# A change to a kernel

A Trainium2 kernel in raw Bass. Each change is traced through the code before it is run; then its result is given, and at the end why.

## The kernel

This version passes the check below. Parts that the changes do not touch are left out, as marked.

~~~python
from contextlib import ExitStack
import concourse.bass as bass
from concourse import mybir
ALU = mybir.AluOpType
ACT = mybir.ActivationFunctionType
AX = mybir.AxisListType.X
F32 = mybir.dt.float32
F32R = mybir.dt.float32r
BF16 = mybir.dt.bfloat16
U32 = mybir.dt.uint32
P = 128
HALF = 512
# ... lines 13 to 18 left out
def wait(eng, sem, value):
    if isinstance(value, int) and value <= 0:
        return
    eng.wait_ge(sem, value)
def flamingo_gated_layer(nc, x, ctx, mask, g_xattn, g_ffn, Wq, bq, Wk, bk, Wv, bv, W2, scale, scale1, out):
    B, C, T = x.shape
    S = ctx.shape[2]
    HEADS, D = 16, C // 16
    CB = C // P
    QH = P // D
    QUADS = C // P
    NQ = B * QUADS
    SJ = S // P
    TH = T // HALF
    TC = HALF // P
    KC = T // P
    INV_SQRT_D = 1.0 / float(D) ** 0.5
# ... lines 36 to 43 stand in the diff
    kx_scr = nc.dram_tensor("kx_scr", [2, B, QUADS, S], F32, kind="Internal").ap()
    tm_scr = nc.dram_tensor("tm_scr", [B, QUADS, T], F32, kind="Internal").ap()
    ctxs = ExitStack()
    with ctxs:
        def sem(name, stack=ctxs):
            return stack.enter_context(nc.semaphore(name))
        def sb(name, shape, dt, stack=ctxs):
            return stack.enter_context(nc.sbuf_tensor(name, shape, dt))
# ... lines 52 to 55 left out
        ones = sb("ones", [P, D], F32)
        neg_half = sb("neg_half", [P, CB], F32)
        w2q = sb("w2q", [P, KC, T], BF16)
# ... lines 59 to 63 left out
        def f8_step(step, y, big, q, isnan):
# ... lines 65 to 70 left out
            if step == 3:
                return nc.vector.tensor_tensor(q, y, big, ALU.subtract)
# ... lines 73 to 75 left out
        with ExitStack() as st:
            w_names = ("k", "v", "q")
            w_hi = {w: sb(f"w_hi_{w}", [P, CB, C], F32R, st) for w in w_names}
            w_lo = {w: sb(f"w_lo_{w}", [P, CB, C], F32R, st) for w in w_names}
            bias_q = sb("bias_q", [P, CB], F32, st)
            bias_k = sb("bias_k", [P, CB], F32, st)
            bias_v = sb("bias_v", [P, C], F32, st)
            sm_cols = sb("sm_cols", [P, B * SJ], F32, st)
            bank = [pb(f"bank{i}", [P, HALF], F32, st) for i in range(8)]
            with ExitStack() as su:
                w_nat = sb("w_nat", [P, 3, CB, C], F32, su)
                m_nat = sb("m_nat", [B * SJ, P], F32, su)
                m_rows = sb("m_rows", [B, T], F32, su)
                qx = sb("qx", [B, 2, T], F32R, su)
                kx = sb("kx", [B, 2, S], F32R, su)
# ... lines 91 to 99 left out
                hi_done = sem("hi_done", su)
                lo_done = sem("lo_done", su)
# ... lines 102 to 106 left out
                with nc.Block() as block:
                    @block.sync
                    def _(sp):
# ... lines 110 to 114 left out
                        for r in range(2):
                            for q in range(QUADS):
                                sp.dma_start(qx_scr[r, :, q, :], qx[:, r, :].bitcast(F32)).then_inc(stored, 16)
                                sp.dma_start(kx_scr[r, :, q, :], kx[:, r, :].bitcast(F32)).then_inc(stored, 16)
                        for q in range(QUADS):
                            sp.dma_start(tm_scr[:, q, :], m_rows[:, :]).then_inc(stored, 16)
                        wait(sp, stored, 16 * 5 * QUADS)
# ... lines 122 to 130 left out
                    def _(act):
                        act.dma_start(bias_k[:, :], bk.rearrange("(a p) -> p a", p=P), allow_slow_non_contiguous=True).then_inc(bias_loaded, 16)
                        act.dma_start(bias_q[:, :], bq.rearrange("(a p) -> p a", p=P), allow_slow_non_contiguous=True).then_inc(bias_loaded, 16)
                        act.dma_start(bias_v[:, :], bv.partition_broadcast(P)).then_inc(bias_loaded, 16)
                        for n, g in enumerate((g_xattn, g_ffn, scale, scale1)):
                            act.dma_start(gl[:, n:n + 1], g.partition_broadcast(P)).then_inc(gates_loaded, 16)
                        wait(act, gates_loaded, 64)
                        act.activation(gt[:, 0:2], gl[:, 0:2], ACT.Tanh).then_inc(tanh_done, 1)
                        for n, w in enumerate(w_names):
                            for cb in range(CB):
                                i = n * CB + cb
                                wait(act, w_turned, i + 1)
                                act.activation(w_hi[w][:, cb], bank[i % 6][:, :], ACT.Copy).then_inc(hi_done, 1)
                        wait(act, bias_loaded, 48)
                    @block.tensor
                    def _(pe):
                        wait(pe, ident_done, 2)
                        for n in range(3):
                            wait(pe, w_loaded[n], 16)
                            for cb in range(CB):
                                i = n * CB + cb
                                wait(pe, lo_done, i - 5)
# ... lines 153 to 157 left out
                        nc.tensor.transpose(bank[7][:, 0:B * SJ], m_nat[:, :], ident_f[0:B * SJ, 0:B * SJ]).then_inc(m_turned, 1)
                    @block.vector
                    def _(dve):
# ... lines 161 to 168 left out
                        for n, w in enumerate(w_names):
                            for cb in range(CB):
                                i = n * CB + cb
                                wait(dve, hi_done, i + 1)
                                nc.vector.tensor_tensor(w_lo[w][:, cb], bank[i % 6][:, :], w_hi[w][:, cb].bitcast(F32),
                                                        ALU.subtract).then_inc(lo_done, 1)
                        wait(dve, m_turned, 1)
                        chain(nc.vector.tensor_copy(sm_cols[:, :], bank[7][:, 0:B * SJ]))
                        chain(nc.vector.tensor_scalar(qx[:, 0, :], m_rows[:, :], -NEG_Q, None, ALU.mult))
                        nc.vector.tensor_scalar(qx[:, 1, :], m_rows[:, :], 1.0, NEG_Q, ALU.subtract, ALU.mult).then_inc(extra_done, 1)
                        nc.vector.tensor_scalar(kx[:, 0, :], m_rows[:, :], 1.0, -NEG_K, ALU.subtract, ALU.mult).then_inc(extra_done, 1)
# ... lines 180 to 187 left out
            with ExitStack() as pr:
                c_raw = sb("c_raw", [P, CB, S], F32, pr)
                x_raw = sb("x_raw", [P, CB, T], F32, pr)
                c_hi = sb("c_hi", [P, CB, S], F32R, pr)
                c_lo = sb("c_lo", [P, CB, S], F32R, pr)
                xn = x_raw
                x_hi = sb("x_hi", [P, CB, T], F32R, pr)
                x_lo = sb("x_lo", [P, CB, T], F32R, pr)
                m_b = sb("m_b", [P, T], F32, pr)
                m_bs = sb("m_bs", [P, T], F32, pr)
                stats = sb("stats", [P, CB, 2, 6], F32, pr)
                mv = sb("mv", [P, CB, 2], F32, pr)
                sm_now = sb("sm_now", [P, SJ], F32, pr)
                credit = sb("credit", [P, 1], F32, pr)
                W2B = KC // B
                w2f = sb("w2f", [P, W2B, T], F32, pr)
                w2big = sb("w2big", [P, T], F32, pr)
                w2nan = sb("w2nan", [P, T], BF16, pr)
                w2_loaded = sem("w2_loaded", pr)
                w2_chain = sem("w2_chain", pr)
                w2_done = sem("w2_done", pr)
                ve = sb("ve", [P, CB], F32, pr)
# ... lines 210 to 215 stand in the diff
                chi_done = sem("chi_done", pr)
                clo_done = sem("clo_done", pr)
                xhi_done = sem("xhi_done", pr)
                xlo_done = sem("xlo_done", pr)
                xn_done = sem("xn_done", pr)
                stats_done = sem("stats_done", pr)
                ve_done = sem("ve_done", pr)
                rstd_done = sem("rstd_done", pr)
                sm_set = sem("sm_set", pr)
                mbs_done = sem("mbs_done", pr)
# ... lines 226 to 232 stand in the diff
                G = 2 * GK + GV
                def run(eng, batch):
                    batch(0, True)
                    if B > 2:
                        with eng.Fori(1, B - 1) as b:
                            batch(b, True)
                    batch(B - 1, False)
                with nc.Block() as block:
                    @block.gpsimd
                    def _(pool):
# ... lines 243 to 248 stand in the diff
                        def batch(b, more):
# ... lines 250 to 269 stand in the diff
                            wait(act, clo_done, b * CB)
                            for cb in range(CB):
                                act.dma_start(c_raw[:, cb], ctx[b, cb * P:(cb + 1) * P, :]).then_inc(c_loaded[cb], 16)
                        def load_x(b):
                            wait(act, xlo_done, b * CB)
                            for cb in range(CB):
                                act.dma_start(x_raw[:, cb], x[b, cb * P:(cb + 1) * P, :]).then_inc(x_loaded[cb], 16)
                        def load_w2(b):
                            wait(act, w2_done, b)
                            act.dma_start(w2f[:, :, :], W2[bass.ds(b * (W2B * P), W2B * P), :].rearrange("(a p) n -> p a n", p=P)).then_inc(w2_loaded, 16)
                        def split_ctx(b):
                            wait(act, group_done, b * G - GK)
# ... lines 282 to 287 stand in the diff
                            wait(act, group_done, b * G)
# ... lines 289 to 294 stand in the diff
                                nc.scalar.activation(stage[:, g % STG], stage[:, g % STG], ACT.Copy,
                                                     scale=sm_now[:, j:j + 1]).then_inc(v_masked, 1)
                            if more:
# ... lines 298 to 303 stand in the diff
                        split_ctx(0)
                        run(act, batch)
                    @block.tensor
                    def _(pe):
                        def batch(b, more):
                            for g in range(G):
                                ready, hi, lo = (clo_done, c_hi, c_lo) if g < GK + GV else (xlo_done, x_hi, x_lo)
                                wait(pe, evacuated, b * G + g + 1 - NB)
                                acc = bank[g % NB][:, :]
                                for cb in range(CB):
                                    if g in (0, GK + GV):
                                        wait(pe, ready, b * CB + cb + 1)
                                    if GK <= g < GK + GV:
                                        j = g - GK
                                        s = slice(j * P, (j + 1) * P)
                                        pairs = ((hi[:, cb, s], w_hi["v"][:, cb]), (lo[:, cb, s], w_hi["v"][:, cb]),
                                                 (hi[:, cb, s], w_lo["v"][:, cb]))
                                    else:
                                        w, gg = ("k", g) if g < GK else ("q", g - GK - GV)
                                        o = slice((gg // 2) * P, (gg // 2 + 1) * P)
                                        s = slice((gg % 2) * HALF, (gg % 2 + 1) * HALF)
                                        pairs = ((w_hi[w][:, cb, o], hi[:, cb, s]), (w_lo[w][:, cb, o], hi[:, cb, s]),
                                                 (w_hi[w][:, cb, o], lo[:, cb, s]))
# ... lines 327 to 329 left out
                                last.then_inc(group_done, 1)
                        run(pe, batch)
                    @block.vector
                    def _(dve):
                        def low_ctx(b):
                            for cb in range(CB):
                                wait(dve, chi_done, b * CB + cb + 1)
                                nc.vector.tensor_tensor(c_lo[:, cb], c_raw[:, cb], c_hi[:, cb].bitcast(F32),
# ... lines 338 to 344 stand in the diff
                            else:
                                bias, m, gg = (bias_k, m_b, g) if g < GK else (bias_q, m_bs, g - GK - GV)
                                s = slice((gg % 2) * HALF, (gg % 2 + 1) * HALF)
                                nc.vector.scalar_tensor_tensor(to, acc, bias[:, gg // 2:gg // 2 + 1], m[:, s],
                                                               ALU.add, ALU.mult).then_inc(evacuated, 1)
                        def round_w2(b):
                            wait(dve, w2_loaded, 16 * (b + 1))
                            for a in range(W2B):
                                wf = w2f[:, a]
                                q = w2q[:, bass.ds(b * W2B + a, 1), :].rearrange("p a n -> p (a n)")
# ... lines 355 to 361 left out
                        def batch(b, more):
                            for cb in range(CB):
                                wait(dve, x_loaded[cb], 16 * (b + 1))
                                for h in range(2):
                                    nc.vector.bn_stats(stats[:, cb, h], x_raw[:, cb, h * HALF:(h + 1) * HALF]).then_inc(stats_done, 1)
                            wait(dve, v_masked, b * GV)
                            wait(dve, stats_done, 3 * CB * b + 2 * CB)
                            nc.vector.tensor_copy(sm_now[:, :], sm_cols[:, bass.ds(b * SJ, SJ)]).then_inc(sm_set, 1)
# ... lines 370 to 374 left out
                            for cb in range(CB):
                                nc.vector.tensor_scalar(xn[:, cb], x_raw[:, cb], mv[:, cb, 0:1], rstd[:, cb:cb + 1],
                                                        ALU.subtract, ALU.mult).then_inc(xn_done, 1)
                            wait(dve, m_loaded, 16 * (b + 1))
                            wait(dve, evacuated, b * G)
                            nc.vector.tensor_scalar(m_bs[:, :], m_b[:, :], INV_SQRT_D, None, ALU.mult).then_inc(mbs_done, 1)
                            for g in range(GK // 2):
                                evacuate(b, g)
                            for cb in range(CB):
                                wait(dve, xhi_done, b * CB + cb + 1)
                                nc.vector.tensor_tensor(x_lo[:, cb], xn[:, cb], x_hi[:, cb].bitcast(F32),
                                                        ALU.subtract).then_inc(xlo_done, 1)
                            for g in range(GK // 2, GK + GV // 2):
                                evacuate(b, g)
                            round_w2(b)
                            for g in range(GK + GV // 2, GK + GV):
# ... lines 391 to 394 left out
                            for g in range(GK + GV, G):
                                evacuate(b, g)
                        low_ctx(0)
                        run(dve, batch)
        with ExitStack() as at:
            NSLOT = 2 * SJ * QH
            KX, KS = 98, 100
            PR = 4
            XLEAD = 24
            k_st = [sb(f"k_st{i}", [P, QH, S], F32R, at) for i in range(2)]
            q_st = [sb(f"q_st{i}", [P, TH, QH, HALF], F32R, at) for i in range(2)]
# ... lines 406 to 417 stand in the diff
            max_rows = sb("max_rows", [2 * QH * TC, P], F32R, at)
            o_raw = sb("o_raw", [P, TH, HALF], F32, at)
            den = sb("den", [P, HALF], F32, at)
            den_c = sb("den_c", [P, HALF // 32], F32, at)
            inv_c = sb("inv_c", [P, HALF // 32], F32, at)
            tm_c = sb("tm_c", [P, TH, HALF // 32], F32, at)
            inv_b = sb("inv_b", [P, TH, HALF], F32, at)
            res = [sb(f"res{i}", [P, T], F32, at) for i in range(2)]
            y = sb("y", [P, T], F32, at)
            big = sb("big", [P, T], F32, at)
            y8 = sb("y8", [P, T], BF16, at)
            isnan = sb("isnan", [P, T], BF16, at)
# ... lines 430 to 432 left out
            ve2 = sb("ve2", [P, 1], F32, at)
            rs2 = sb("rs2", [P, 1], F32, at)
            rss = sb("rss", [P, 1], F32, at)
            s_bank = [pb(f"s_bank{i}", [P, HALF], F32, at) for i in range(2)]
            x_bank = [pb(f"x_bank{i}", [P, HALF], F32, at) for i in range(2)]
            o_bank = pb("o_bank", [P, HALF], F32, at)
            d_bank = pb("d_bank", [P, HALF], F32, at)
            m_bank = pb("m_bank", [P, HALF], F32, at)
# ... lines 441 to 451 stand in the diff
            max_turned = sem("max_turned", at)
            max_copied = sem("max_copied", at)
            max_set = sem("max_set", at)
            scores_ready = sem("scores_ready", at)
            exp_done = sem("exp_done", at)
            pair_done = sem("pair_done", at)
            pv_done = sem("pv_done", at)
            den_done = sem("den_done", at)
            o_copied = sem("o_copied", at)
            den_copied = sem("den_copied", at)
            den_moved = sem("den_moved", at)
            inv_done = sem("inv_done", at)
# ... lines 464 to 470 stand in the diff
            y8_copied = sem("y8_copied", at)
# ... lines 472 to 481 stand in the diff
                return i // 32, i % 32 // 8, i % 8 // 2, i % 2
            def run(eng, period):
                for n in range(-2, 2):
                    period(n, n % 2)
                with eng.Fori(1, NQ // 2 - 1) as i:
                    period(2 * i, 0)
                    period(2 * i + 1, 1)
                for n in range(NQ - 2, NQ + 2):
                    period(n, n % 2)
            with nc.Block() as block:
                @block.tensor
                def _(pe):
# ... lines 494 to 500 stand in the diff
                    def scores_for_max(m, p, i):
                        th, h, tc, sh = tile_of_max(i)
                        if i == 0:
                            wait(pe, stacked, 16 * STACK_DMAS * (m + 1))
                        wait(pe, max_done, NSLOT * m + i - 1)
                        nc.tensor.matmul(x_bank[i % 2][:, :], q_st[p][0:KX, th, h, tc * P:(tc + 1) * P],
                                         k_st[p][0:KX, h, sh * HALF:(sh + 1) * HALF],
                                         start=True, stop=True).then_inc(x_ready, 1)
# ... lines 509 to 515 stand in the diff
                        for h in range(QH):
                            last = nc.tensor.matmul(o_bank[D * h:D * (h + 1), :], v_t[p][:, j, D * h:D * (h + 1)],
                                                    probs[:, c % PR, h, :], start=(j == 0), stop=(j == SJ - 1))
                        last.then_inc(pv_done, 1)
                    def denominators(m, r):
                        th, i = r // 4, r % 4
                        if i == 0:
                            wait(pe, den_copied, 2 * m + th)
                        wait(pe, pair_done, SJ * m + r + 1)
                        for h in range(QH):
                            last = nc.tensor.matmul(d_bank[D * h:D * (h + 1), :], ones[:, :], pair_sum[:, r % 2, h, :],
# ... lines 527 to 540 left out
                    def ffn(m, half, kc):
# ... lines 542 to 544 left out
                        last = nc.tensor.matmul(f_bank[:, :], y8_t[:, kc, :], w2q[:, kc, half * HALF:(half + 1) * HALF],
# ... lines 546 to 548 left out
                    def period(n, p):
                        for k in range(NSLOT):
                            if real(n):
                                scores(n, p, k)
                            m, odd, i = maxima_at(n, k)
                            if real(m):
                                scores_for_max(m, (p + odd) % 2, i)
                            if k % 4 == 0:
                                if k >= 8 and real(n):
                                    times_v(n, p, (k - 8) // 4)
                                if k < 8 and real(n - 1):
                                    times_v(n - 1, 1 - p, 14 + k // 4)
                            if k % 8 == 2:
                                if k >= 18 and real(n):
                                    denominators(n, (k - 18) // 8)
                                if k < 18 and real(n - 1):
                                    denominators(n - 1, 6 + k // 8)
                            if k == 27 and real(n):
                                turn_max(n, 1)
                            if k == 59 and real(n + 1):
                                turn_max(n + 1, 0)
                            if k == 54 and real(n - 1):
                                turn_y8(n - 1)
                            if 2 <= k < 2 + KC and real(n - 2):
                                ffn(n - 2, 0, k - 2)
                            if 13 <= k < 13 + KC and real(n - 2):
# ... lines 575 to 577 left out
                def _(act):
                    def exp(n, k):
                        c, h = k // QH, k % QH
                        if h == 0:
                            wait(act, pv_done, 2 * SJ * n + c - PR + 1)
                            wait(act, pair_done, SJ * n + c // 2 - PR // 2 + 1)
                        wait(act, scores_ready, NSLOT * n + k + 1)
                        nc.scalar.activation(probs[:, c % PR, h, :], s_bank[k % 2][:, :], ACT.Exp).then_inc(exp_done, 1)
                    def copy_o(m, th):
                        wait(act, pv_done, 2 * SJ * m + SJ * (th + 1))
                        wait(act, norm_done, NORM_STEPS * (m - 1) + 1)
# ... lines 589 to 610 stand in the diff
                                exp(n, k)
                            if k == 5 and real(n - 1):
                                copy_o(n - 1, 1)
                            if k == 12 and real(n - 1):
                                copy_den(n - 1, 1)
                            if k == 28 and real(n):
                                copy_max(n, 1)
                            if k == 37 and real(n):
# ... lines 619 to 626 stand in the diff
                                copy_max(n + 1, 0)
                    run(act, period)
                @block.vector
                def _(dve):
                    def maximum(m, i):
                        th, h, tc, sh = tile_of_max(i)
                        if i % 32 == 0:
                            wait(dve, negmax_done, 3 * (2 * m + th - 1))
                        wait(dve, x_ready, NSLOT * m + i + 1)
                        at = h * TC + tc
                        nc.vector.tensor_reduce(part_max[:, th, sh, at:at + 1], x_bank[i % 2][:, :], AX,
                                                ALU.max).then_inc(max_done, 1)
                    def negate_max(m, th):
                        done = 3 * (2 * m + th)
                        wait(dve, max_done, NSLOT * m + 32 * (th + 1))
                        wait(dve, negmax_done, done)
                        nc.vector.tensor_tensor(row_max[:, :], part_max[:, th, 0], part_max[:, th, 1], ALU.max).then_inc(negmax_done, 1)
                        wait(dve, negmax_done, done + 1)
                        wait(dve, max_turned, 2 * m + th)
                        R = QH * TC
                        nc.vector.tensor_scalar(neg_max[:, 0:R], row_max[:, :], -1.0, None, ALU.mult).then_inc(negmax_done, 1)
                        wait(dve, negmax_done, done + 2)
                        nc.vector.scalar_tensor_tensor(neg_max[:, R:2 * R], row_max[:, :], -1.0, neg_max[:, 0:R].bitcast(F32),
# ... lines 650 to 660 stand in the diff
                        x1 = res[p]
                        if step != 4:
# ... lines 663 to 673 stand in the diff
                        elif step == 4:
                            ins = nc.vector.bn_aggr(mv2[:, :], st2[:, :, :])
                        elif step == 5:
                            wait(dve, rs2_done, m)
                            ins = nc.vector.tensor_scalar(ve2[:, :], mv2[:, 1:2], EPS, None, ALU.add)
                        elif step == 6:
                            wait(dve, rs2_done, m + 1)
                            ins = nc.vector.tensor_tensor(rss[:, :], rs2[:, :], scl[:, :], ALU.mult)
                        elif step == 7:
                            ins = nc.vector.tensor_scalar(y[:, :], x1[:, :], mv2[:, 0:1], rss[:, 0:1], ALU.subtract, ALU.mult)
# ... lines 684 to 688 left out
                    def add_ffn(m, p, half):
                        s = slice(half * HALF, (half + 1) * HALF)
                        wait(dve, ffn_done, 2 * m + half + 1)
                        nc.vector.scalar_tensor_tensor(res[p][:, s], f_bank[:, :], g2[:, 0:1], res[p][:, s], ALU.mult,
# ... lines 693 to 695 left out
                    def period(n, p):
                        for k in range(NSLOT):
                            m, odd, i = maxima_at(n, k)
                            if NORM_AT.get(k) == 4 and real(n - 1):
                                wait(dve, norm_done, NORM_STEPS * (n - 1) + 4)
                            if real(m):
                                maximum(m, i)
                            if k == 11 and real(n - 2):
                                add_ffn(n - 2, p, 0)
                            if k == 16 and real(n - 1):
                                invert(n - 1, 1)
                            if k == 22 and real(n - 2):
                                add_ffn(n - 2, p, 1)
                            if k == 23 and real(n):
                                negate_max(n, 1)
                            if k == 48 and real(n):
                                invert(n, 0)
                            if k == 55 and real(n + 1):
                                negate_max(n + 1, 0)
                            if k in NORM_AT and real(n - 1):
                                norm(n - 1, 1 - p, NORM_AT[k])
                    run(dve, period)
                @block.gpsimd
                def _(pool):
                    def add_pair(n, r):
                        wait(pool, exp_done, NSLOT * n + 2 * QH * (r + 1))
# ... lines 722 to 731 stand in the diff
                                add_pair(n, r)
# ... lines 733 to 740 stand in the diff
                    nc.gpsimd.memset(neg_max[:, :].bitcast(F32), 0.0).then_inc(init_done, 1)
                    run(pool, period)
                @block.sync
                def _(sp):
                    qx_q = qx_scr.rearrange("r b q t -> r (b q) t")
                    kx_q = kx_scr.rearrange("r b q t -> r (b q) t")
                    tm_q = tm_scr.rearrange("b q t -> (b q) t")
# ... lines 748 to 795 stand in the diff
                    def period(n, p):
# ... lines 797 to 804 stand in the diff
                        if real(n):
                            load_tm(n)
                        if real(n - 2):
                            store(n - 2, p)
                        if real(n):
                            set_max(n, 1, p)
                            load_res(n, p)
                            move_den(n, 0)
                            move_inv(n, 0)
                        if real(n + 1):
# ... lines 815 to 820 left out
def kernel(**inputs):
# ... lines 822 to 827 left out
    for name in _INS:
        a = _np.ascontiguousarray(inputs[name])
        arrays[f"in_{name}_dram"] = a
        args.append(nc.dram_tensor(f"in_{name}_dram", a.shape, _mybir.dt.from_np(a.dtype), kind="ExternalInput").ap())
    shape = arrays["in_x_dram"].shape
    args.append(nc.dram_tensor("out_0_dram", shape, _mybir.dt.float32, kind="ExternalOutput").ap())
# ... lines 834 to 836 left out
~~~

## The check

Each version is built for the chip and then run in the instruction-level simulator with its race detector on. The run must end, and the outputs must be finite and agree with the reference within bounds. A version can fail by a data race, a semaphore race, a deadlock, NaN or inf, wrong values, a read of memory that it has not written, or a refusal by the build. The simulator fills memory that was never written with NaN and refuses most reads of bytes that still belong to an earlier tile. The race detector takes semaphore waits and drains, with what follows from them, as order. Queue order serves between TensorE's matmuls and transposes, except in the row-tile case below; on another engine it does not order a compute instruction's write after an earlier compute instruction's read, whatever the distance. It also counts as data races, when nothing orders them, two engines on one PSUM bank and 32-partition quadrant, reads included; two matmuls from different row tiles of one tiling mode into one bank and quadrant; and two Pool instructions in which different Q7 cores both read or both write the same 16 partitions, the cores being counted from each operand's start partition. A wait on an engine's compute instruction covers its earlier compute instructions. Most reads of SBUF or PSUM bytes last written under another tensor's name are refused, padding included.

## Change 1, to the kernel above

~~~diff
--- before.py
+++ after.py
@@ -36,8 +36,8 @@
     assert (C, T, S, D, TH) == (512, 1024, 1024, 32, 2)
     x_rows = x.rearrange("b c t -> (b c) t")
     out_rows = out.rearrange("b c t -> (b c) t")
-    q_scr = nc.dram_tensor("q_scr", [B * C, T], F32, kind="Internal").ap()
-    k_scr = nc.dram_tensor("k_scr", [B * C, S], F32, kind="Internal").ap()
+    q_scr = nc.dram_tensor("q_scr", [2, B * C, T], F32, kind="Internal").ap()
+    k_scr = nc.dram_tensor("k_scr", [2, B * C, S], F32, kind="Internal").ap()
     v_scr = nc.dram_tensor("v_scr", [NQ, S, P], F32, kind="Internal").ap()
     inv_scr = nc.dram_tensor("inv_scr", [TH, QH, HALF], F32, kind="Internal").ap()
     qx_scr = nc.dram_tensor("qx_scr", [2, B, QUADS, T], F32, kind="Internal").ap()
@@ -210,6 +210,8 @@
                 rstd = sb("rstd", [P, CB], F32, pr)
                 STG = 4
                 stage = sb("stage", [P, STG, HALF], F32, pr)
+                stage_hi = sb("stage_hi", [P, 2, HALF], F32R, pr)
+                stage_lo = sb("stage_lo", [P, 2, HALF], F32R, pr)
                 c_loaded = [sem(f"c_loaded{i}", pr) for i in range(CB)]
                 x_loaded = [sem(f"x_loaded{i}", pr) for i in range(CB)]
                 m_loaded = sem("m_loaded", pr)
@@ -226,7 +228,10 @@
                 group_done = sem("group_done", pr)
                 evacuated = sem("evacuated", pr)
                 v_masked = sem("v_masked", pr)
-                stage_stored = [sem(f"stage_stored{i}", pr) for i in range(STG)]
+                v_stored = [sem(f"v_stored{i}", pr) for i in range(STG)]
+                qk_hi = sem("qk_hi", pr)
+                qk_lo = sem("qk_lo", pr)
+                qk_stored = [sem(f"qk_stored{i}", pr) for i in range(2)]
                 NB = len(bank)
                 GK = CB * 2
                 GV = SJ
@@ -243,6 +248,12 @@
                         def batch(b, more):
                             wait(pool, ve_done, b + 1)
                             nc.gpsimd.tensor_tensor(rstd[:, :], ve[:, :], neg_half[:, :], ALU.pow).then_inc(rstd_done, 1)
+                            for e in range(2 * GK):
+                                wait(pool, qk_hi, b * 2 * GK + e + 1)
+                                wait(pool, qk_stored[e % 2], 32 * (b * GK + e // 2))
+                                g = e if e < GK else e + GV
+                                nc.gpsimd.tensor_tensor(stage_lo[:, e % 2], stage[:, g % STG], stage_hi[:, e % 2].bitcast(F32),
+                                                        ALU.subtract).then_inc(qk_lo, 1)
                         run(pool, batch)
                     @block.sync
                     def _(sp):
@@ -250,20 +261,24 @@
                             wait(sp, evacuated, b * G)
                             sp.dma_start(m_b[:, :], mask[b, 0, :].partition_broadcast(P)).then_inc(m_loaded, 16)
                             for g in range(G):
-                                src = stage[:, g % STG]
                                 if GK <= g < GK + GV:
                                     j = g - GK
                                     wait(sp, v_masked, b * GV + j + 1)
                                     dst = v_scr[bass.ds(b * QUADS, QUADS), j * P:(j + 1) * P, :].rearrange("q s d -> s q d")
-                                    src = src.rearrange("p (q d) -> p q d", q=QUADS)
-                                else:
-                                    wait(sp, evacuated, b * G + g + 1)
-                                    to, gg = (k_scr, g) if g < GK else (q_scr, g - GK - GV)
-                                    dst = to[bass.ds(b * C + (gg // 2) * P, P), (gg % 2) * HALF:(gg % 2 + 1) * HALF]
-                                sp.dma_start(dst, src).then_inc(stage_stored[g % STG], 16)
+                                    src = stage[:, g % STG].rearrange("p (q d) -> p q d", q=QUADS)
+                                    sp.dma_start(dst, src).then_inc(v_stored[g % STG], 16)
+                                    continue
+                                to, gg, e = (k_scr, g, g) if g < GK else (q_scr, g - GK - GV, g - GV)
+                                s = slice((gg % 2) * HALF, (gg % 2 + 1) * HALF)
+                                wait(sp, qk_lo, b * 2 * GK + e + 1)
+                                for part, src in ((0, stage_hi), (1, stage_lo)):
+                                    sp.dma_start(to[part, bass.ds(b * C + (gg // 2) * P, P), s],
+                                                 src[:, e % 2].bitcast(F32)).then_inc(qk_stored[e % 2], 16)
                         run(sp, batch)
                         for i in range(STG):
-                            wait(sp, stage_stored[i], 16 * B * (G // STG))
+                            wait(sp, v_stored[i], 16 * B * (GV // STG))
+                        for i in range(2):
+                            wait(sp, qk_stored[i], 32 * B * GK)
                     @block.scalar
                     def _(act):
                         def load_ctx(b):
@@ -282,6 +297,11 @@
                             for cb in range(CB):
                                 wait(act, c_loaded[cb], 16 * (b + 1))
                                 nc.scalar.activation(c_hi[:, cb], c_raw[:, cb], ACT.Copy).then_inc(chi_done, 1)
+                        def high(b, g):
+                            e = g if g < GK else g - GV
+                            wait(act, evacuated, b * G + g + 1)
+                            wait(act, qk_stored[e % 2], 32 * (b * GK + e // 2))
+                            nc.scalar.activation(stage_hi[:, e % 2], stage[:, g % STG], ACT.Copy).then_inc(qk_hi, 1)
                         def batch(b, more):
                             if more:
                                 load_ctx(b + 1)
@@ -289,6 +309,8 @@
                             for cb in range(CB):
                                 wait(act, xn_done, b * CB + cb + 1)
                                 nc.scalar.activation(x_hi[:, cb], xn[:, cb], ACT.Copy).then_inc(xhi_done, 1)
+                            for g in range(GK):
+                                high(b, g)
                             for g in range(GK, GK + GV):
                                 j = g - GK
                                 wait(act, evacuated, b * G + g + 1)
@@ -298,6 +320,8 @@
                                 load_x(b + 1)
                                 load_w2(b + 1)
                                 split_ctx(b + 1)
+                            for g in range(GK + GV, G):
+                                high(b, g)
                         load_ctx(0)
                         load_x(0)
                         load_w2(0)
@@ -338,7 +362,10 @@
                                                         ALU.subtract).then_inc(clo_done, 1)
                         def evacuate(b, g):
                             wait(dve, group_done, b * G + g + 1)
-                            wait(dve, stage_stored[g % STG], 16 * (b * (G // STG) + g // STG))
+                            if GK <= g - STG < GK + GV:
+                                wait(dve, v_stored[g % STG], 16 * (b * (GV // STG) + (g - STG - GK) // STG + 1))
+                            else:
+                                wait(dve, qk_lo, b * 2 * GK + (g - STG if g < GK + STG else g - STG - GV) + 1)
                             acc, to = bank[g % NB][:, :], stage[:, g % STG]
                             if GK <= g < GK + GV:
                                 nc.vector.tensor_tensor(to, acc, bias_v[:, :], ALU.add).then_inc(evacuated, 1)
@@ -406,12 +433,6 @@
             probs = sb("probs", [P, PR, QH, HALF], F32, at)
             pair_sum = sb("pair_sum", [P, 2, QH, HALF], F32, at)
             v_t = [sb(f"v_t{i}", [P, SJ, P], F32, at) for i in range(2)]
-            k_raw = sb("k_raw", [P, S], F32, at)
-            q_raw = sb("q_raw", [P, T], F32, at)
-            k_hi = sb("k_hi", [P, S], F32R, at)
-            k_lo = sb("k_lo", [P, S], F32R, at)
-            q_hi = sb("q_hi", [P, T], F32R, at)
-            q_lo = sb("q_lo", [P, T], F32R, at)
             part_max = sb("part_max", [P, TH, 2, QH * TC], F32, at)
             row_max = sb("row_max", [P, QH * TC], F32, at)
             neg_max = sb("neg_max", [P, P], F32R, at)
@@ -441,11 +462,8 @@
             f_bank = pb("f_bank", [P, HALF], F32, at)
             f_bank_b = f_bank[:, :].bitcast(BF16)
             init_done = sem("init_done", at)
-            raw_loaded = sem("raw_loaded", at)
-            hi_done = sem("split_hi_done", at)
-            lo_done = sem("split_lo_done", at)
             stacked = sem("stacked", at)
-            v_loaded = sem("v_loaded", at)
+            v_loaded = [sem(f"v_loaded{i}", at) for i in range(2)]
             x_ready = sem("x_ready", at)
             max_done = sem("max_done", at)
             negmax_done = sem("negmax_done", at)
@@ -464,7 +482,7 @@
             inv_moved = sem("inv_moved", at)
             inv_spread = sem("inv_spread", at)
             tm_loaded = sem("tm_loaded", at)
-            res_loaded = sem("res_loaded", at)
+            res_loaded = [sem(f"res_loaded{i}", at) for i in range(2)]
             norm_done = sem("norm_done", at)
             rs2_done = sem("rs2_done", at)
             y8_turned = sem("y8_turned", at)
@@ -472,10 +490,12 @@
             ffn_done = sem("ffn_done", at)
             ffn_added = sem("ffn_added", at)
             out_stored = sem("out_stored", at)
-            STACK_DMAS = 8 * QH
+            STACK_DMAS = 4 + 4 * TH
             NORM_STEPS = 14
             def real(n):
                 return not isinstance(n, int) or 0 <= n < NQ
+            def loads_of_parity(m, p):
+                return 8 * (m - p) + 16
             def maxima_at(n, k):
                 return (n + 1, 1, k - XLEAD) if k >= XLEAD else (n, 0, k + NSLOT - XLEAD)
             def tile_of_max(i):
@@ -494,7 +514,7 @@
                     def scores(n, p, k):
                         th, j, h = k // 32, k % 32 // QH, k % QH
                         if j == 0 and h == 0:
-                            wait(pe, max_set, 32 * (2 * n + th + 1))
+                            wait(pe, max_set, 16 * (2 * n + th + 1))
                         wait(pe, exp_done, NSLOT * n + k - 1)
                         nc.tensor.matmul(s_bank[k % 2][:, :], k_st[p][0:KS, h, j * P:(j + 1) * P],
                                          q_st[p][0:KS, th, h, :], start=True, stop=True).then_inc(scores_ready, 1)
@@ -509,7 +529,7 @@
                     def times_v(m, p, c):
                         th, j = c // SJ, c % SJ
                         if c == 0:
-                            wait(pe, v_loaded, 16 * (m + 1))
+                            wait(pe, v_loaded[p], loads_of_parity(m, p))
                         if j == 0:
                             wait(pe, o_copied, 2 * m + th)
                         wait(pe, exp_done, NSLOT * m + QH * (c + 1))
@@ -589,22 +609,16 @@
                         nc.scalar.activation(o_raw[:, th], o_bank[:, :], ACT.Copy).then_inc(o_copied, 1)
                     def copy_den(m, th):
                         wait(act, den_done, SJ * m + 4 * (th + 1))
-                        wait(act, den_moved, 16 * QH * (2 * m + th))
+                        wait(act, den_moved, 16 * (2 * m + th))
                         nc.scalar.activation(den[:, :], d_bank[:, :], ACT.Copy).then_inc(den_copied, 1)
                     def copy_max(m, th):
                         wait(act, max_turned, 2 * m + th + 1)
-                        wait(act, max_set, 32 * (2 * m + th))
+                        wait(act, max_set, 16 * (2 * m + th))
                         nc.scalar.activation(max_rows[:, :], m_bank[0:2 * QH * TC, 0:P], ACT.Copy).then_inc(max_copied, 1)
                     def copy_y8(m):
                         wait(act, y8_turned, m + 1)
                         wait(act, ffn_done, 2 * m)
                         nc.scalar.activation(y8_t[:, :, :].rearrange("p k m -> p (k m)"), f_bank_b, ACT.Copy).then_inc(y8_copied, 1)
-                    def split_hi(m, what):
-                        if what == 0:
-                            wait(act, raw_loaded, 32 * (m + 1))
-                            wait(act, stacked, 16 * STACK_DMAS * m)
-                        hi, raw = ((k_hi, k_raw), (q_hi, q_raw))[what]
-                        nc.scalar.activation(hi[:, :], raw[:, :], ACT.Copy).then_inc(hi_done, 1)
                     def period(n, p):
                         for k in range(NSLOT):
                             if real(n):
@@ -619,8 +633,6 @@
                                 copy_o(n, 0)
                             if k == 44 and real(n):
                                 copy_den(n, 0)
-                            if k in (47, 50) and real(n + 2):
-                                split_hi(n + 2, (k - 47) // 3)
                             if k == 55 and real(n - 1):
                                 copy_y8(n - 1)
                             if k == 60 and real(n + 1):
@@ -650,11 +662,11 @@
                                                        ALU.mult, ALU.subtract).then_inc(negmax_done, 1)
                     def invert(m, th):
                         done = 2 * (2 * m + th)
-                        wait(dve, den_moved, 16 * QH * (2 * m + th + 1))
+                        wait(dve, den_moved, 16 * (2 * m + th + 1))
                         wait(dve, inv_moved, 16 * (2 * m + th))
                         nc.vector.reciprocal(inv_c[:, :], den_c[:, :]).then_inc(inv_done, 1)
                         wait(dve, inv_done, done + 1)
-                        wait(dve, tm_loaded, 16 * QH * (m + 1))
+                        wait(dve, tm_loaded, 16 * TH * (m + 1))
                         nc.vector.scalar_tensor_tensor(inv_c[:, :], inv_c[:, :], g1[:, 0:1], tm_c[:, th], ALU.mult,
                                                        ALU.mult).then_inc(inv_done, 1)
                     def norm(m, p, step):
@@ -663,11 +675,11 @@
                             wait(dve, norm_done, NORM_STEPS * m + step)
                         if step == 0:
                             wait(dve, o_copied, 2 * (m + 1))
-                            wait(dve, inv_spread, 16 * QH * 2 * (m + 1))
+                            wait(dve, inv_spread, 16 * 2 * (m + 1))
                             ins = nc.vector.tensor_tensor(y[:, :], o_raw[:, :, :].rearrange("p a t -> p (a t)"),
                                                           inv_b[:, :, :].rearrange("p a t -> p (a t)"), ALU.mult)
                         elif step == 1:
-                            wait(dve, res_loaded, 16 * (m + 1))
+                            wait(dve, res_loaded[p], loads_of_parity(m, p))
                             ins = nc.vector.tensor_tensor(x1[:, :], x1[:, :], y[:, :], ALU.add)
                         elif step in (2, 3):
                             ins = nc.vector.bn_stats(st2[:, step - 2], x1[:, (step - 2) * HALF:(step - 1) * HALF])
@@ -722,10 +734,6 @@
                         wait(pool, den_done, SJ * n + r - 1)
                         a = 2 * r % PR
                         nc.gpsimd.tensor_tensor(pair_sum[:, r % 2], probs[:, a], probs[:, a + 1], ALU.add).then_inc(pair_done, 1)
-                    def split_lo(m, what):
-                        wait(pool, hi_done, 2 * m + what + 1)
-                        hi, lo, raw = ((k_hi, k_lo, k_raw), (q_hi, q_lo, q_raw))[what]
-                        nc.gpsimd.tensor_tensor(lo[:, :], raw[:, :], hi[:, :].bitcast(F32), ALU.subtract).then_inc(lo_done, 1)
                     def period(n, p):
                         for r in range(SJ):
                             if real(n):
@@ -733,8 +741,6 @@
                             if r == 3 and real(n - 1):
                                 wait(pool, norm_done, NORM_STEPS * (n - 1) + 6)
                                 nc.gpsimd.tensor_tensor(rs2[:, :], ve2[:, :], neg_half[:, 0:1], ALU.pow).then_inc(rs2_done, 1)
-                            if r in (5, 6) and real(n + 2):
-                                split_lo(n + 2, r - 5)
                     for i in range(2):
                         nc.gpsimd.memset(k_st[i][96:P, :, :].bitcast(F32), 1.0).then_inc(init_done, 1)
                         wait(pool, init_done, i + 1)
@@ -748,48 +754,41 @@
                     def stack(m, p):
                         wait(sp, scores_ready, NSLOT * (m - 1))
                         wait(sp, x_ready, NSLOT * (m - 1))
-                        wait(sp, lo_done, 2 * (m + 1))
-                        wait(sp, hi_done, 2 * (m + 1))
-                        for h in range(QH):
-                            rows = slice(D * h, D * (h + 1))
-                            for at, part in ((0, k_hi), (32, k_hi), (64, k_lo)):
-                                sp.dma_start(k_st[p][at:at + D, h, :].bitcast(F32), part[rows, :].bitcast(F32)).then_inc(stacked, 16)
-                            sp.dma_start(k_st[p][96:98, h, :].bitcast(F32), kx_q[:, bass.ds(m, 1), :].rearrange("r o t -> r (o t)")).then_inc(stacked, 16)
-                            for at, part in ((0, q_hi), (32, q_lo), (64, q_hi)):
-                                sp.dma_start(q_st[p][at:at + D, :, h, :].bitcast(F32), part[rows, :].bitcast(F32).rearrange("d (a t) -> d a t", a=TH)).then_inc(stacked, 16)
-                            sp.dma_start(q_st[p][96:98, :, h, :].bitcast(F32), qx_q[:, bass.ds(m, 1), :].rearrange("r o (a t) -> r (o a) t", a=TH)).then_inc(stacked, 16)
+                        rows = bass.ds(m * P, P)
+                        k_part = [k_scr[part, rows, :].rearrange("(h d) s -> d h s", d=D) for part in range(2)]
+                        q_part = [q_scr[part, rows, :].rearrange("(h d) (a t) -> d a h t", d=D, a=TH) for part in range(2)]
+                        for at, part in ((0, 0), (D, 1), (2 * D, 0)):
+                            sp.dma_start(k_st[p][at:at + D, :, :].bitcast(F32), k_part[part]).then_inc(stacked, 16)
+                        sp.dma_start(k_st[p][96:98, :, :].bitcast(F32), kx_q[:, bass.ds(m, 1), :].broadcast_to((2, QH, S))).then_inc(stacked, 16)
+                        for at, part in ((0, 0), (D, 0), (2 * D, 1)):
+                            for th in range(TH):
+                                sp.dma_start(q_st[p][at:at + D, th, :, :].bitcast(F32), q_part[part][:, th]).then_inc(stacked, 16)
+                        for th in range(TH):
+                            row = qx_q[:, bass.ds(m, 1), th * HALF:(th + 1) * HALF]
+                            sp.dma_start(q_st[p][96:98, th, :, :].bitcast(F32), row.broadcast_to((2, QH, HALF))).then_inc(stacked, 16)
                     def load_v(m, p):
                         wait(sp, pv_done, 2 * SJ * (m - 1))
-                        sp.dma_start(v_t[p][:, :, :], v_scr[bass.ds(m, 1), :, :].rearrange("o (j s) d -> s (o j) d", s=P)).then_inc(v_loaded, 16)
-                    def load_raw(m):
-                        wait(sp, lo_done, 2 * m)
-                        wait(sp, hi_done, 2 * m)
-                        sp.dma_start(k_raw[:, :], k_scr[bass.ds(m * P, P), :]).then_inc(raw_loaded, 16)
-                        sp.dma_start(q_raw[:, :], q_scr[bass.ds(m * P, P), :]).then_inc(raw_loaded, 16)
+                        sp.dma_start(v_t[p][:, :, :], v_scr[bass.ds(m, 1), :, :].rearrange("o (j s) d -> s (o j) d", s=P)).then_inc(v_loaded[p], 16)
                     def move_den(m, th):
                         wait(sp, den_copied, 2 * m + th + 1)
-                        for h in range(QH):
-                            sp.dma_start(den_c[D * h:D * (h + 1), :], den[D * h:D * h + 1, :]).then_inc(den_moved, 16)
+                        sp.dma_start(den_c[:, :], den[0:P:D, :]).then_inc(den_moved, 16)
                     def move_inv(m, th):
                         wait(sp, inv_done, 2 * (2 * m + th + 1))
                         sp.dma_start(inv_scr[th].rearrange("h (u v) -> (h u) v", u=D), inv_c[:, :]).then_inc(inv_moved, 16)
                         wait(sp, inv_moved, 16 * (2 * m + th + 1))
                         wait(sp, norm_done, NORM_STEPS * (m - 1) + 1)
-                        for h in range(QH):
-                            sp.dma_start(inv_b[D * h:D * (h + 1), th, :], inv_scr[th, h, :].partition_broadcast(D)).then_inc(inv_spread, 16)
+                        sp.dma_start(inv_b[:, th, :], inv_scr[th].unsqueeze(1).broadcast_to((QH, D, HALF))).then_inc(inv_spread, 16)
                     def load_tm(m):
-                        wait(sp, inv_spread, 16 * QH * 2 * m)
-                        for h in range(QH):
-                            sp.dma_start(tm_c[D * h:D * (h + 1), :, :], tm_q[bass.ds(m, 1), :].rearrange("o (a u v) -> u (o a) v", a=TH, u=D)).then_inc(tm_loaded, 16)
+                        wait(sp, inv_spread, 16 * 2 * m)
+                        for th in range(TH):
+                            row = tm_q[bass.ds(m, 1), th * HALF:(th + 1) * HALF]
+                            sp.dma_start(tm_c[:, th, :], row.broadcast_to((QH, HALF))).then_inc(tm_loaded, 16)
                     def set_max(m, th, p):
                         wait(sp, max_copied, 2 * m + th + 1)
-                        R = QH * TC
-                        for r in range(2):
-                            sp.dma_start(q_st[p][KX + r:KX + r + 1, th, :, :].bitcast(F32),
-                                         max_rows[r * R:(r + 1) * R, :].bitcast(F32)).then_inc(max_set, 16)
+                        sp.dma_start(q_st[p][KX:KS, th, :, :].bitcast(F32), max_rows[:, :].bitcast(F32)).then_inc(max_set, 16)
                     def load_res(m, p):
                         wait(sp, out_stored, 16 * (m - 1))
-                        sp.dma_start(res[p][:, :], x_rows[bass.ds(m * P, P), :]).then_inc(res_loaded, 16)
+                        sp.dma_start(res[p][:, :], x_rows[bass.ds(m * P, P), :]).then_inc(res_loaded[p], 16)
                     def store(m, p):
                         wait(sp, ffn_added, 2 * (m + 1))
                         sp.dma_start(out_rows[bass.ds(m * P, P), :], res[p][:, :]).then_inc(out_stored, 16)
@@ -797,8 +796,6 @@
                         if real(n + 1):
                             stack(n + 1, 1 - p)
                             load_v(n + 1, 1 - p)
-                        if real(n + 2):
-                            load_raw(n + 2)
                         if real(n - 1):
                             move_den(n - 1, 1)
                             move_inv(n - 1, 1)
~~~

### Trace

1. The diff, hunk by hunk.
- `q_scr`, `k_scr` gain a leading dim of 2 (hi, lo).
- `stage_hi`, `stage_lo` are new: [P, 2, 512] F32R, 4 KiB per partition each.
- `stage_stored` becomes `v_stored[4]`, `qk_hi`, `qk_lo`, `qk_stored[2]`.
- Pool gains 16 subtractions per batch; SP stores hi and lo; Act gains `high`; DVE's `evacuate` waits differently.
- Attention loses `k_raw`, `q_raw`, `k_hi`, `k_lo`, `q_hi`, `q_lo`, `load_raw`, `split_hi`, `split_lo` and their semaphores.
- `v_loaded` and `res_loaded` are split by parity; `STACK_DMAS` becomes 12; per-head DMAs in `stack`, `move_den`, `move_inv`, `load_tm` merge, and so do the two of `set_max`.

2. Stage slots. Here CB=4, GK=8, GV=8, G=24, STG=4. `evacuate(b, g)` must wait for the last readers of slot g%4, group g-4.
- g=0: the else branch gives `qk_lo >= 16b - 3`, index 16b-4, which is e=12 of batch b-1, group 20. Slot 0 matches.
- g=11: `qk_lo >= 16b + 8`, e=7, group 7.
- g=12: `v_stored[0] >= 16*(2b+1)`, group 8's store. g=19: `v_stored[3] >= 16*(2b+2)`, group 15.
- g=20: g-4-8=8, `qk_lo >= 16b + 9`, e=8, group 16. g=23: e=11, group 19.
Stage is read by Act in `high` and by Pool. Pool waits `qk_hi`, so `qk_lo` covers both reads. Closed.

3. Hi/lo buffers. Could slot e%2 be overwritten while a store reads it? Act and Pool both wait `qk_stored[e % 2] >= 32*(b*GK + e//2)`. At e=2, b=0: 32, which is both stores of e=0. At e=15: 32*(8b+7). At e=0, b=1: 256 = 32*8, all eight of batch 0. The store of e is issued only after `qk_lo` e, itself after that wait, so two DMAs sharing one semaphore never mix with the next pair: each wait is the exact total issued. Pool's read of `stage_hi` precedes SP's store, hence Act's next write. The closing waits are `16*B*2` and `32*B*8`: right.

4. A circular wait in the projection?
- Act order: `load_ctx(b+1)`, x_hi, `high` 0..7, masks 8..15, `load_x`, `load_w2`, `split_ctx(b+1)`, `high` 16..23.
- DVE order: xn, evacuate 0..3, x_lo, evacuate 4..11, `round_w2`, evacuate 12..15, (lines 391-394 unseen), evacuate 16..23.
- evacuate(4) needs `qk_lo` for e=0, which needs Act past x_hi; x_hi needs only xn. `high(b,2)` needs the e=0 store; SP gets there after m_b.
- evacuate(12) needs v store 0, whose mask follows `high` 7, which needs evacuate 7, already past.
- `split_ctx(b+1)` waits groups 0..15 of batch b; PE's group 15 needs evacuation 8 only. `load_w2(b+1)` needs `round_w2(b)`, after evacuate 11, which needs e=7. No cycle there.
- Next batch: Pool computes `rstd` for b+1 only after all 16 subtractions of b. Those need Act's `high(b, 23)` and DVE's evacuation 23, both of batch b. DVE waits for `rstd` only after that. Closed.

5. Legality. Pool reads `stage` and `stage_hi` in SBUF and writes F32R, never PSUM; the removed `split_lo` had the same form. All start at partition 0, so core k serves its own 16 partitions.

6. Space in the projection: w2q 16, weights 48, bias_v 2, six context and input buffers 96, masks 8, w2big and w2nan 6, stage 8, new 8: 192 KiB, plus w2f at (8/B)*4 KiB and small tiles. B is not printed: B=4 gives 200, B=8 gives 196, under the roughly 208 KiB usable figure in the Trainium skill's SBUF page; B=2 would reach it. A total cannot be formed. Attention shrinks by 24 KiB.

7. `stack` layout. k rows hold hi, lo, hi; q rows hold hi, hi, lo. Products: khi·qhi, klo·qhi, khi·qlo, the same three terms as before in another order. Rearranging `(h d) s -> d h s` puts head h's row d at partition d, as the old per-head copies did. DMAs: 3+1 for k, 6+2 for q = 12 = 4+4*2. kx and qx broadcast over heads on the DRAM side; a repeating source is allowed.

8. Merged DMAs.
- `den[0:P:D, :]` is 4×512, `den_c` 128×16: partition 32h+u gets den[32h, 16u..], as before.
- `load_tm`: 4 copies of 512 into 128×16 gives t=16u+v. `inv_b`: 4×32×512 fills 128×512.
- `set_max`: 32×128 into 2×2048; partition 98 gets rows 0..15, 99 gets 16..31.
The old forms already paired unequal shapes of equal size ([1,4,512] with [16,128]). Each operand here keeps partitions in dim 0. Counts: `den_moved` 16 per (m, th), `inv_spread` 16, `tm_loaded` 32 per m, `max_set` 16; all waits were rescaled to those.

9. The removed waits. Old `split_hi` waited for all earlier `stacked`, ordering `stack(m)` after `stack(m-1)`. Can increments of two stacks now mix under `stacked >= 192*(m+1)`? At the end of period n, SP runs the work under `if real(n + 1)` (its body is unseen; the pattern is `set_max(n+1, 0)`). That waits on `max_copied`, hence on PE's maxima for n+1, hence on that `stacked` wait. Independently, for m>=1 `stack(m+1)` waits `scores_ready >= 64*m`, and PE passed the wait for stack m at slot 24 of period m-1. For stack(1) only the first argument serves; `max_set` for (0,0) has to be produced there since scores of 0 need it. Closed.

10. Parity counts: `8*(m-p)+16` gives m=0:16, m=1:16, m=2:32, m=3:32. `load_v(m)` waits all P·V of m-2, after PE's wait on that semaphore. `load_res(m)` waits the store of m-2, after norm of m-2. No mixed increments.

11. Another order went with `lo_done`: Pool's memsets of `k_st[96:P]` and `neg_max` precede `split_lo`, and `stack` waited on it. Does SP still have an order before writing `k_st[p][96:98]`? `init_done` is incremented on all three memsets, the last having no printed wait; SP's lines before and at `run` (815 to 820) are left out, so a wait there cannot be seen. If absent, kx and the memset would race. The increment on the last memset, `neg_max`, has a use only if some engine waits for it, and DVE, Act and PE show no such wait, which leaves SP. This stays the main doubt, not a shown fault.

12. Other buffers: `inv_scr[th]` is rewritten after `load_tm` waited all earlier spreads; `den_c` after `inv_done`; `tm_c` after `inv_spread`; `max_rows` after `max_set`. `k_scr` and `q_scr` were stored completely before the first Block ends.

13. Weighing: counts, layouts and orders close. The riskiest new access is the kx write into `k_st[p][96:98]`, closed only by an unseen SP wait on `init_done`; the riskiest printed one is the reuse of `stage_hi`, closed by `wait(act, qk_stored[e % 2], 32 * (b * GK + e // 2))`. The forecast is a pass, with a data race at the memset as the alternative.

Verdict before the run: it passes the check (chance of passing: 76 in 100).

### Result

The version passed the check.

## Why change 1 passed

A near version failed with a semaphore race:

~~~text
SemaphoreRace: PE (I-2980) waits for semaphore $150 v_loaded >= 16, which can be met by SP (I-9198) (incremented it to 16) and also by SP (I-9213) (incremented it to 32): on hardware the wait may pass after either.
~~~

From that version to this one (the hunks that bear on the fault; 3 others are left out):

~~~diff
--- before.py
+++ after.py
@@ -464,5 +464,5 @@
             init_done = sem("init_done", at)
             stacked = sem("stacked", at)
-            v_loaded = sem("v_loaded", at)
+            v_loaded = [sem(f"v_loaded{i}", at) for i in range(2)]
             x_ready = sem("x_ready", at)
             max_done = sem("max_done", at)
@@ -495,4 +495,6 @@
             def real(n):
                 return not isinstance(n, int) or 0 <= n < NQ
+            def loads_of_parity(m, p):
+                return 8 * (m - p) + 16
             def maxima_at(n, k):
                 return (n + 1, 1, k - XLEAD) if k >= XLEAD else (n, 0, k + NSLOT - XLEAD)
@@ -528,5 +530,5 @@
                         th, j = c // SJ, c % SJ
                         if c == 0:
-                            wait(pe, v_loaded, 16 * (m + 1))
+                            wait(pe, v_loaded[p], loads_of_parity(m, p))
                         if j == 0:
                             wait(pe, o_copied, 2 * m + th)
@@ -767,5 +769,5 @@
                     def load_v(m, p):
                         wait(sp, pv_done, 2 * SJ * (m - 1))
-                        sp.dma_start(v_t[p][:, :, :], v_scr[bass.ds(m, 1), :, :].rearrange("o (j s) d -> s (o j) d", s=P)).then_inc(v_loaded, 16)
+                        sp.dma_start(v_t[p][:, :, :], v_scr[bass.ds(m, 1), :, :].rearrange("o (j s) d -> s (o j) d", s=P)).then_inc(v_loaded[p], 16)
                     def move_den(m, th):
                         wait(sp, den_copied, 2 * m + th + 1)
~~~

The place likeliest to break is the load of V for the first two `m`. In `load_v(m, p)` the only wait is `wait(sp, pv_done, 2 * SJ * (m - 1))`: -16 for m=0 and 0 for m=1, so neither waits. The waits of `stack(1)` are also 0. Both loads can thus be in flight before `times_v(0)`.

With one semaphore, `v_loaded >= 16` could be met by either load. The near version's message says this: SP (I-9198) brings it to 16, SP (I-9213) to 32; these are likely the loads for m=0 and m=1. Now `.then_inc(v_loaded[p], 16)` and `wait(pe, v_loaded[p], loads_of_parity(m, p))` separate them: 16, 16, 32, 32 for m=0 to 3. `load_v(2)` waits `pv_done >= 16`, which PE reaches only after its wait for load 0.

The rule comes from the message; the DMA page likewise asks for one semaphore per in-flight slot.

The earlier kernel shared one semaphore too. There `stack(1)` waited `lo_done >= 4`, which follows `raw_loaded >= 64`, met by loads issued after `load_v(0)`. The earlier kernel passed the check, so this order likely satisfied the checker. The DMA page says completion is not FIFO per issuing engine, as when the later DMA runs on fewer engines than the earlier one, so such a protection does not hold for every pair of loads.

The trace in hindsight. The forecast was right. Step 10 decided it: 16, 16, 32, 32 recount, and the `pv_done` wait keeps loads of one parity apart. Step 9 asked what the removed waits had ordered, but only for `stacked`, not for `v_loaded`.

Step 12 is false in "before the first Block ends": `k_scr` and `q_scr` are stored in the projection Block, the second printed; the setup Block comes first. Step 4 is wrong in two details that make no cycle: `x_hi` also waits `group_done >= b * G`, not only xn, and PE's group 15 waits `evacuated >= b * G + 8`, which is the evacuation of group 7, not 8.

Step 11's "which leaves SP" is a guess, since lines of PE and DVE are left out as well. Step 9 also leaned on the unseen body under `if real(n + 1)`. The pass settles for the checker the doubts over `init_done`, the unformed space total of step 6 and the merged DMAs, without showing which unseen line orders the memsets.

To carry over. When a change removes waits from a DMA-issuing queue, check for each semaphore still shared by successive loads whether the next load can be issued both before the consumer's wait for the previous one has passed and before the previous load is known to have completed, starting with the first trips, where waits on counts of zero or less order nothing.
